# A change to a kernel

A Trainium2 kernel in Tile for eight cores. Each change is traced through the code before it is run; then its result is given, and at the end why.

## The inputs

From the reference program:

~~~python
kernel_name = 'mk_prb_d1_jaxref_r8_2a11e2'
_drawn_inputs = setup_float32
def setup_float32(seed: int=0):
    np.random.seed(seed)
    _w = jnp.asarray
    def _L0_attn_setup():
        import jax, jax.numpy as jnp
        import numpy as np
        NUM_HEADS = 16
        def _rope_tables(seq_len, head_dim, dtype):
            pos = jnp.arange(seq_len, dtype=jnp.float32)
            inv = jnp.power(10000.0, -2.0 * jnp.arange(head_dim // 2, dtype=jnp.float32) / head_dim)
            ang = pos[:, None] * inv[None, :]
            cos = jnp.repeat(jnp.cos(ang), 2, axis=-1).astype(dtype)
            sin = jnp.repeat(jnp.sin(ang), 2, axis=-1).astype(dtype)
            return (cos[None, None], sin[None, None])
        def _rotate_half_interleaved(x):
            x2 = jnp.stack([-x[..., 1::2], x[..., ::2]], axis=-1)
            return x2.reshape(x.shape)
        key = jax.random.key(0)
        k0, k1, k2, k3 = jax.random.split(key, 4)
        B, N, C = (2, 256, 128)
        s = 1.0 / np.sqrt(C)
        return {'x': jax.random.normal(k0, (B, N, C), dtype=jnp.float32), 'Wq': jax.random.normal(k1, (C, C), dtype=jnp.float32) * s, 'Wk': jax.random.normal(k2, (C, C), dtype=jnp.float32) * s, 'Wv': jax.random.normal(k3, (C, C), dtype=jnp.float32) * s}
    _L0_attn_in = _L0_attn_setup()
    def _L0_ffn_setup():
        import jax, jax.numpy as jnp
        import numpy as np
        B, S, E, H, NE, TOP_K = (4, 256, 128, 256, 8, 2)
        key = jax.random.key(0)
        ks = jax.random.split(key, 5)
        s = 0.02
        return {'x': jax.random.normal(ks[0], (B, S, E), jnp.float32), 'w1': jax.random.normal(ks[1], (NE, E, H), jnp.float32) * s, 'b1': jnp.zeros((NE, H), jnp.float32), 'w2': jax.random.normal(ks[2], (NE, H, H), jnp.float32) * s, 'b2': jnp.zeros((NE, H), jnp.float32), 'w3': jax.random.normal(ks[3], (NE, H, E), jnp.float32) * s, 'b3': jnp.zeros((NE, E), jnp.float32), 'gate_w': jax.random.normal(ks[4], (E, NE), jnp.float32) * s, 'gate_b': jnp.zeros((NE,), jnp.float32)}
    _L0_ffn_in = _L0_ffn_setup()
    _d = {'L0_attn_x': _L0_attn_in['x'], 'L0_attn_Wq': _L0_attn_in['Wq'], 'L0_attn_Wk': _L0_attn_in['Wk'], 'L0_attn_Wv': _L0_attn_in['Wv'], 'L0_ffn_w1': _L0_ffn_in['w1'], 'L0_ffn_b1': _L0_ffn_in['b1'], 'L0_ffn_w2': _L0_ffn_in['w2'], 'L0_ffn_b2': _L0_ffn_in['b2'], 'L0_ffn_w3': _L0_ffn_in['w3'], 'L0_ffn_b3': _L0_ffn_in['b3'], 'L0_ffn_gate_w': _L0_ffn_in['gate_w'], 'L0_ffn_gate_b': _L0_ffn_in['gate_b']}
    _x0 = _d['L0_attn_x']
    _d['L0_attn_x'] = jax.random.normal(jax.random.fold_in(jax.random.key(0), 1), (4, 1024, 128), dtype=_x0.dtype)
    del _x0
    return _d
def setup_float32(seed=0):
    import zlib
    import numpy as np
    out = dict(_drawn_inputs(seed))
    spreads = {'L0_ffn_b1': (0.0, 0.8),
     'L0_ffn_b2': (0.0, 0.8),
     'L0_ffn_b3': (0.0, 0.333),
     'L0_ffn_gate_b': (0.0, 0.47)}
    factors = {'L0_ffn_w1': 8.0, 'L0_ffn_w2': 8.0, 'L0_ffn_w3': 8.0, 'L0_ffn_gate_w': 2.893}
    for name, (base, spread) in spreads.items():
        noise = np.random.default_rng([zlib.crc32(name.encode()), seed]).standard_normal(out[name].shape)
        drawn = base * np.exp(spread * noise) if base else spread * noise
        out[name] = jnp.asarray(drawn.astype(out[name].dtype))
    for name, factor in factors.items():
        out[name] = (out[name] * factor).astype(out[name].dtype)
    return out
def setup_inputs():
    return {k: jnp.asarray(v).astype(jnp.bfloat16) for k, v in setup_float32(0).items()}
~~~

## The kernel

This version passes the check below.

~~~python
import contextlib
import numpy as np
import ml_dtypes
from concourse import mybir
import concourse.bass as bass
ACTF = mybir.ActivationFunctionType
ALU = mybir.AluOpType
AX = mybir.AxisListType
F32 = mybir.dt.float32
BF = mybir.dt.bfloat16
XA = (("core_a", "core_b"), None, None)
NH, D, C, NE, HID = 16, 8, 128, 8, 256
BS, NB = 64, 24
NS = BS * NB
HS = NS // 2
I32 = mybir.dt.int32
I16 = mybir.dt.int16
def input_shard_spec():
    return {"L0_attn_x": XA}
def _consts():
    bf = ml_dtypes.bfloat16
    inv = np.power(10000.0, -2.0 * np.arange(4, dtype=np.float32) / 8).astype(np.float32)
    freq = inv[(np.arange(128) % 8) // 2]
    tab = np.zeros((128, 2, 2, 512), np.float32)
    col = np.arange(512)
    tok = (col % 128) * 4 + col // 128
    for h in range(2):
        ang = ((h * 512 + tok).astype(np.float32)[None, :] * freq[:, None]).astype(np.float32)
        tab[:, 0, h] = np.cos(ang)
        tab[:, 1, h] = np.sin(ang)
    ident = np.eye(128, dtype=np.float32)
    mask = np.zeros((128, 4), np.float32)
    mask[np.arange(128), (np.arange(128) % 32) // 8] = 1.0
    cb = np.zeros((128, 272), np.float32)
    cb[:, 0:128] = ident
    cb[:, 128:256] = np.arange(128)[:, None] < np.arange(128)[None, :]
    e = np.arange(8)
    cb[0:8, 256:264] = BS * (e[:, None] < e[None, :])
    cb[0:8, 264:272] = e[:, None] <= e[None, :]
    return tab.astype(bf), cb.astype(bf), mask
def kernel(tc, ins, outs):
    with contextlib.ExitStack() as ctx:
        _body(ctx, tc, ins, outs)
def _body(ctx, tc, ins, outs):
    nc = tc.nc
    tab_np, idb_np, mask_np = _consts()
    tab_d = nc.inline_tensor(tab_np, name="rope_tab")
    idb_d = nc.inline_tensor(idb_np, name="ident_bf")
    mask_d = nc.inline_tensor(mask_np, name="mask_f32")
    x = ins["L0_attn_x"]
    out = outs[0]
    wp = ctx.enter_context(tc.sbuf_pool(name="w", bufs=1))
    sp = ctx.enter_context(tc.sbuf_pool(name="s", bufs=2))
    every = wp.tile([128, 8, 512], BF, name="every")
    fin = wp.tile([128, 4, C], BF, name="fin")
    with contextlib.ExitStack() as c2:
        c2.enter_context(tc.manual_schedule())
        _compute(c2, tc, ins, x, wp, sp, fin, tab_d, idb_d, mask_d)
    with tc.collective(replica_groups=[list(range(8))], shared_outs=[every[:]], sems=1) as cc:
        (recv,) = cc.sems
        cc.remote_dma_broadcast_einops(every[:], fin[:].rearrange("p i c -> p (i c)"), remote_sem=recv, repeat="R p f -> S p R f")
        cc.wait_inc(recv, 16, acquire=[every[:]])
    nc.sync.dma_start(out=out[:, :, :].rearrange("b (h p i) c -> p (b h) (i c)", h=2, i=4), in_=every[:])
def _compute(ctx, tc, ins, x, wp, sp, fin, tab_d, idb_d, mask_d):
    nc = tc.nc
    V, A, T, G = nc.vector, nc.scalar, nc.tensor, nc.gpsimd
    pp = ctx.enter_context(tc.psum_pool(name="ps", bufs=1))
    def mtile(shape, dt, name):
        return pp.tile(shape, dt, tag="M", bufs=1, name=name)
    def stile(name):
        return pp.tile([128, 3, 512], F32, tag="S", bufs=2, name=name)
    xin = wp.tile([128, 2, 4, C], BF, name="xin")
    wqkv = wp.tile([128, 3, C], BF, name="wqkv")
    cb = wp.tile([128, 272], BF, name="cb")
    idb, tri, tri8 = cb[:, 0:128], cb[:, 128:256], cb[0:8, 256:272]
    tab = wp.tile([128, 2, 2, 512], BF, name="tab")
    mask = wp.tile([128, 4], F32, name="mask")
    wall = wp.tile([128, NE, 1024], BF, name="wall")
    gw = wp.tile([128, NE], BF, name="gw")
    b12 = wp.tile([128, 2, HID], BF, name="b12")
    gb = wp.tile([128, NE], BF, name="gb")
    b3 = wp.tile([NE, C], BF, name="b3")
    nc.sync.dma_start(out=xin[:], in_=x[0, :, :].rearrange("(h p i) c -> p h i c", h=2, i=4))
    A.dma_start(out=wqkv[:, 0, :], in_=ins["L0_attn_Wq"][:, :])
    nc.sync.dma_start(out=wqkv[:, 1, :], in_=ins["L0_attn_Wk"][:, :])
    A.dma_start(out=cb[:], in_=idb_d[:, :])
    nc.sync.dma_start(out=tab[:], in_=tab_d[:, :, :, :])
    A.dma_start(out=wqkv[:, 2, :], in_=ins["L0_attn_Wv"][:, :])
    G.dma_start(out=mask[:], in_=mask_d[:, :])
    half_v = V.partition_id() % 2
    G.dma_start(out=gw[:], in_=ins["L0_ffn_gate_w"][:, :])
    V.memset(b12[:], 0.0)
    G.dma_start(out=b12[0:NE, 0, :], in_=ins["L0_ffn_b1"][:, :])
    G.dma_start(out=b12[0:NE, 1, :], in_=ins["L0_ffn_b2"][:, :])
    G.dma_start(out=gb[:], in_=ins["L0_ffn_gate_b"][None, :].to_broadcast([128, NE]))
    G.dma_start(out=b3[:], in_=ins["L0_ffn_b3"][:, :])
    nc.sync.dma_start(out=wall[:, :, 0:256], in_=ins["L0_ffn_w1"][:, :, :].rearrange("e c h -> c e h"))
    for k in range(2):
        nc.sync.dma_start(out=wall[:, :, 256 + k * 256:512 + k * 256], in_=ins["L0_ffn_w2"][:, k * 128:(k + 1) * 128, :].rearrange("e h m -> h e m"))
    for k in range(2):
        nc.sync.dma_start(out=wall[:, :, 768 + k * 128:896 + k * 128], in_=ins["L0_ffn_w3"][:, k * 128:(k + 1) * 128, :].rearrange("e h c -> h e c"))
    ones = wp.tile([128, 128], BF, name="ones")
    eps = wp.tile([128, 1], F32, name="eps")
    warm = wp.tile([128, 1], F32, name="warm")
    V.memset(eps[:], 1e-5)
    V.memset(warm[:], 1.0)
    V.memset(ones[:], 1.0)
    A.activation(warm[:], warm[:], ACTF.Sqrt)
    vaug = wp.tile([128, 8, NH, 32], BF, name="vaug")
    io8 = wp.tile([128, NE], F32, name="io8")
    V.memset(vaug[:].bitcast(mybir.dt.uint32), 0)
    G.memset(vaug[:, :, :, D:D + 1], 1.0)
    G.iota(io8[:], pattern=[[1, NE]], base=0, channel_multiplier=0, allow_small_or_imprecise_dtypes=True)
    ioS = wp.tile([128, NS], I16, name="ioS")
    G.iota(ioS[:], pattern=[[1, NS]], base=0, channel_multiplier=0, allow_small_or_imprecise_dtypes=True)
    ioB = wp.tile([1, NB], F32, name="ioB")
    G.iota(ioB[:], pattern=[[1, NB]], base=0, channel_multiplier=0, allow_small_or_imprecise_dtypes=True)
    xnT = wp.tile([128, 1024], BF, name="xnT")
    xo = [wp.tile([128, 4, C], BF, name=f"xo{h}") for h in range(2)]
    st = [wp.tile([128, 4, 6], F32, name=f"st{h}") for h in range(2)]
    mv = [wp.tile([128, 4, 2], F32, name=f"mv{h}") for h in range(2)]
    sd = [wp.tile([128, 4], F32, name=f"sd{h}") for h in range(2)]
    rs = [wp.tile([128, 4], F32, name=f"rs{h}") for h in range(2)]
    nm = [wp.tile([128, 4], F32, name=f"nm{h}") for h in range(2)]
    xn = [wp.tile([128, 4, C], BF, name=f"xn{h}") for h in range(2)]
    def ln_stats(h):
        V.tensor_copy(xo[h][:], xin[:, bass.ds(half_v if h == 0 else 1 - half_v, 1), :, :].rearrange("p o i c -> p (o i) c"))
        for i in range(4):
            V.bn_stats(out=st[h][:, i, :], in_=xo[h][:, i, :])
        for i in range(4):
            V.bn_aggr(out=mv[h][:, i, :], in_=st[h][:, i, :])
        A.activation(sd[h][:], mv[h][:, :, 1], ACTF.Sqrt, bias=eps[:])
    def ln_rstd(h):
        V.reciprocal(rs[h][:], sd[h][:])
        V.scalar_tensor_tensor(out=nm[h][:], in0=mv[h][:, :, 0], scalar=-1.0, in1=rs[h][:], op0=ALU.mult, op1=ALU.mult)
    def ln_apply(h, i, eng):
        if eng is A:
            A.activation(xn[h][:, i, :], xo[h][:, i, :], ACTF.Identity, scale=rs[h][:, i:i + 1], bias=nm[h][:, i:i + 1])
        else:
            eng.tensor_scalar(out=xn[h][:, i, :], in0=xo[h][:, i, :], scalar1=rs[h][:, i:i + 1], scalar2=nm[h][:, i:i + 1], op0=ALU.mult, op1=ALU.add)
    wps = mtile([128, 3, C], BF, "wps")
    for k in range(3):
        T.transpose(wps[:, k, :], wqkv[:, k, :], idb)
    wt = wp.tile([128, 3, C], BF, name="wt")
    wr = wp.tile([128, 2, C // 2, 2], BF, name="wr")
    ln_stats(0)
    A.activation(wt[:], wps[:], ACTF.Copy)
    wtp = wt[:, 0:2, :].rearrange("p k (j t) -> p k j t", t=2)
    G.tensor_scalar(out=wr[:, :, :, 0], in0=wtp[:, :, :, 1], scalar1=-1.0, scalar2=None, op0=ALU.mult)
    G.tensor_copy(wr[:, :, :, 1], wtp[:, :, :, 0])
    wrf = wr[:].rearrange("p k j t -> p k (j t)")
    ln_rstd(0)
    tp = pp.tile([128, 512], BF, tag="PV", name="tp")
    for i in range(4):
        ln_apply(0, i, V if i % 2 == 0 else A)
    for i in range(4):
        T.transpose(tp[:, i * 128:(i + 1) * 128], xn[0][:, i, :], idb)
    V.tensor_copy(xnT[:, 0:256], tp[:, 0:256])
    A.activation(xnT[:, 256:512], tp[:, 256:512], ACTF.Copy)
    ln_stats(1)
    A.activation(warm[:], warm[:], ACTF.Exp)
    qT = wp.tile([128, 512], BF, name="qT")
    kT = wp.tile([128, 1024], BF, name="kT")
    qm = wp.tile([128, 4, 512], BF, name="qm")
    def tabs(h, c0, n):
        return tab[:, :, bass.ds(half_v if h == 0 else 1 - half_v, 1), c0:c0 + n].rearrange("p a o t -> p (a o) t")
    def qmask(h, eng):
        eng.tensor_scalar(out=qm[:, h, :], in0=qT[:], scalar1=mask[:, h:h + 1], scalar2=None, op0=ALU.mult)
    su = [stile("su0"), stile("su1")]
    for k in range(2):
        for a, w in ((0, wt), (1, wrf)):
            T.matmul(su[k][:, a, :], lhsT=w[:, k, :], rhs=xnT[:, 0:512], start=True, stop=True)
    tpx = su[0][:, 2, :].bitcast(BF)
    for i in range(4):
        T.transpose(tpx[:, i * 128:(i + 1) * 128], xo[0][:, i, :], idb)
    xT = wp.tile([128, 512], BF, name="xT")
    A.activation(xT[:], tpx[:, 0:512], ACTF.Copy)
    rt = sp.tile([128, 2, 512], BF, name="rt")
    V.tensor_tensor(out=rt[:], in0=su[0][:, 0:2, :], in1=tabs(0, 0, 512), op=ALU.mult)
    V.tensor_tensor(out=qT[:], in0=rt[:, 0, :], in1=rt[:, 1, :], op=ALU.add)
    ln_rstd(1)
    for i in range(4):
        ln_apply(1, i, A)
    qmask(0, V)
    for c0 in (0, 256):
        rt = sp.tile([128, 2, 512], BF, name="rt")
        V.tensor_tensor(out=rt[:, :, 0:256], in0=su[1][:, 0:2, c0:c0 + 256], in1=tabs(0, c0, 256), op=ALU.mult)
        V.tensor_tensor(out=kT[:, c0:c0 + 256], in0=rt[:, 0, 0:256], in1=rt[:, 1, 0:256], op=ALU.add)
    for j in range(1, 4):
        qmask(j, G)
    vp = mtile([128, 4, C], F32, "vp")
    def vproj(q, vp):
        for t in range(4):
            kt = 4 * q + t
            T.matmul(vp[:, t, :], lhsT=xnT[:, kt * 128:(kt + 1) * 128], rhs=wt[:, 2, :], start=(t == 0), stop=(t == 3), skip_group_check=True)
    vproj(0, vp)
    gps = su[1][:, 2, 0:40].rearrange("p (i e) -> p i e", e=NE)
    for i in range(4):
        T.matmul(gps[:, i, :], lhsT=xT[:, i * 128:(i + 1) * 128], rhs=gw[:], start=(i == 0), stop=False, skip_group_check=True)
    T.matmul(gps[:, 4, :], lhsT=ones[:], rhs=gw[:], start=False, stop=True, skip_group_check=True)
    lgr = wp.tile([128, 5, NE], F32, name="lgr")
    A.activation(lgr[:], gps, ACTF.Copy)
    A.activation(vaug[:, 0:4, :, 0:D], vp[:].rearrange("p t (h d) -> p t h d", d=D), ACTF.Copy)
    slots = {}
    def at(n):
        def deco(f):
            slots.setdefault(n, []).append(f)
            return f
        return deco
    rk = wp.tile([128, 2, 512], BF, name="rk")
    @at(0)
    def _():
        tp = mtile([128, 512], BF, "tp1")
        for i in range(4):
            T.transpose(tp[:, i * 128:(i + 1) * 128], xn[1][:, i, :], idb)
        V.tensor_copy(xnT[:, 512:1024], tp[:])
    for a in range(2):
        @at(1 + a)
        def _(a=a):
            kp = mtile([128, 512], F32, "kp")
            T.matmul(kp[:], lhsT=(wt, wrf)[a][:, 1, :], rhs=xnT[:, 512:1024], start=True, stop=True)
            V.tensor_tensor(out=rk[:, a, :], in0=kp[:], in1=tabs(1, 0, 512)[:, a, :], op=ALU.mult)
            if a == 1:
                V.tensor_tensor(out=kT[:, 512:1024], in0=rk[:, 0, :], in1=rk[:, 1, :], op=ALU.add)
    @at(3)
    def _():
        vp = mtile([128, 4, C], F32, "vp1")
        vproj(1, vp)
        V.tensor_copy(vaug[:, 4:8, :, 0:D], vp[:].rearrange("p t (h d) -> p t h d", d=D))
    def bc(ap, n):
        return ap.rearrange("p (i o) -> p i o", o=1).to_broadcast([128, 4, n])
    def be(ap):
        return ap.rearrange("p (o e) -> p o e", o=1).to_broadcast([128, 4, NE])
    lg = wp.tile([128, 4, NE], F32, name="lg")
    gt = wp.tile([128, 4, NE], F32, name="gt")
    oh = wp.tile([128, 2, 4, NE], F32, name="oh")
    m8 = wp.tile([128, 4, 8], F32, name="m8")
    i8 = wp.tile([128, 4, 8], mybir.dt.uint32, name="i8")
    i8f = wp.tile([128, 4, 2], F32, name="i8f")
    gx = wp.tile([128, 4, NE + 2], F32, name="gx")
    mb = wp.tile([128, 4, NE], BF, name="mb")
    mpre = wp.tile([128, 5, NE], BF, name="mpre")
    @at(0)
    def _():
        V.tensor_tensor(out=gt[:], in0=be(lgr[:, 4, :]), in1=bc(mv[0][:, :, 0], NE), op=ALU.mult)
        V.tensor_tensor(out=gt[:], in0=lgr[:, 0:4, :], in1=gt[:], op=ALU.subtract)
        V.tensor_tensor(out=gt[:], in0=gt[:], in1=bc(rs[0][:], NE), op=ALU.mult)
        V.tensor_tensor(out=lg[:], in0=gt[:], in1=be(gb[:]), op=ALU.add)
    @at(1)
    def _():
        for i in range(4):
            V.max(out=m8[:, i, :], in_=lg[:, i, :])
        for i in range(4):
            V.max_index(out=i8[:, i, :], in_max=m8[:, i, :], in_values=lg[:, i, :])
        V.tensor_copy(i8f[:], i8[:, :, 0:2])
    @at(2)
    def _():
        for k in range(2):
            V.tensor_tensor(out=oh[:, k], in0=be(io8[:]), in1=i8f[:, :, k:k + 1].to_broadcast([128, 4, NE]), op=ALU.is_equal)
        V.tensor_tensor(out=mb[:], in0=oh[:, 0], in1=oh[:, 1], op=ALU.add)
        V.memset(mpre[:, 0, :], 0.0)
        for i in range(4):
            V.tensor_tensor(out=mpre[:, i + 1, :], in0=mpre[:, i, :], in1=mb[:, i, :], op=ALU.add)
    @at(4)
    def _():
        V.tensor_tensor(out=gx[:, :, 0:NE], in0=lg[:], in1=m8[:, :, 0:1].to_broadcast([128, 4, NE]), op=ALU.subtract)
        V.tensor_tensor(out=gx[:, :, NE:NE + 2], in0=m8[:, :, 0:2], in1=m8[:, :, 0:1].to_broadcast([128, 4, 2]), op=ALU.subtract)
    rk8 = wp.tile([128, 4, NE], F32, name="rk8")
    nbf = wp.tile([NE, 1], BF, name="nbf")
    nbb = wp.tile([NE, 128], BF, name="nbb")
    @at(4)
    def _():
        rp = mtile([128, 40], F32, "rp")
        T.matmul(rp[:, 0:32], lhsT=tri, rhs=mb[:].rearrange("p i e -> p (i e)"), start=True, stop=False, skip_group_check=True)
        T.matmul(rp[:, 0:32], lhsT=ones[:], rhs=mpre[:, 0:4, :].rearrange("p i e -> p (i e)"), start=False, stop=False, skip_group_check=True)
        T.matmul(rp[0:NE, 32:33], lhsT=mpre[:, 4, :], rhs=ones[:, 0:1], start=False, stop=True, skip_group_check=True)
        ni = wp.tile([NE, 1], I32, name="ni")
        V.tensor_scalar(out=ni[:], in0=rp[0:NE, 32:33], scalar1=float(BS - 1), scalar2=None, op0=ALU.add)
        V.tensor_scalar(out=ni[:], in0=ni[:], scalar1=6, scalar2=None, op0=ALU.logical_shift_right)
        V.tensor_copy(nbf[:], ni[:])
        V.tensor_copy(nbb[:], nbf[:].to_broadcast([NE, 128]))
        V.tensor_copy(rk8[:], rp[:, 0:32].rearrange("p (i e) -> p i e", e=NE))
    posf = wp.tile([128, 2, 4], F32, name="posf")
    posi = wp.tile([128, 2, 4], I32, name="posi")
    eoh = wp.tile([128, NS], BF, name="eoh")
    ebi = wp.tile([1, NB], I32, name="ebi")
    bcol = wp.tile([128, 2], F32, name="bcol")
    br = wp.tile([128, 16], F32, name="br")
    V.memset(bcol[:], 0.0)
    @at(5)
    def _():
        bp = mtile([128, 18], F32, "bp")
        T.matmul(bp[:, 0:16], lhsT=nbb[:], rhs=tri8, start=True, stop=False, skip_group_check=True)
        T.matmul(bp[0:NE, 16:17], lhsT=tri8[:, 0:NE], rhs=nbf[:], start=False, stop=False, skip_group_check=True)
        T.matmul(bp[0:NE, 17:18], lhsT=tri8[:, NE:16], rhs=nbf[:], start=False, stop=True, skip_group_check=True)
        V.tensor_copy(br[:], bp[:, 0:16])
        V.tensor_copy(bcol[0:NE, 0:1], bp[0:NE, 16:17])
        V.tensor_scalar(out=bcol[0:NE, 1:2], in0=bp[0:NE, 17:18], scalar1=float(BS), scalar2=None, op0=ALU.mult)
        eb = wp.tile([1, NB, NE], F32, name="eb")
        V.tensor_tensor(out=eb[:], in0=br[0:1, 8:16].rearrange("p (o e) -> p o e", o=1).to_broadcast([1, NB, NE]), in1=ioB[:].rearrange("p (b o) -> p b o", o=1).to_broadcast([1, NB, NE]), op=ALU.is_le)
        ebs = wp.tile([1, NB], F32, name="ebs")
        V.reduce_sum(out=ebs[:], in_=eb[:], axis=AX.X)
        V.tensor_scalar(out=ebi[:], in0=ebs[:], scalar1=float(NE - 1), scalar2=None, op0=ALU.min)
    wblk = wp.tile([128, NB, 1024], BF, name="wblk")
    @at(6)
    def _():
        V.tensor_tensor(out=rk8[:], in0=rk8[:], in1=be(br[:, 0:NE]), op=ALU.add)
        pk = wp.tile([128, 2, 4, NE], F32, name="pk")
        for k in range(2):
            V.tensor_tensor(out=pk[:, k], in0=oh[:, k], in1=rk8[:], op=ALU.mult)
        V.reduce_sum(out=posf[:], in_=pk[:], axis=AX.X)
        V.tensor_copy(posi[:], posf[:])
        for b0 in range(0, NB, 8):
            _, ev = nc.values_load_multi_w_load_instructions(ebi[0:1, b0:b0 + 8], engines=[mybir.EngineType.SP], min_val=0, max_val=NE - 1, skip_runtime_bounds_check_because="the expert index is a clamped count of at most NE - 1")
            for b in range(8):
                nc.sync.dma_start(out=wblk[:, b0 + b, :], in_=wall[:, bass.ds(ev[b], 1), :].rearrange("p o f -> p (o f)"))
        ef = wp.tile([128, NS], BF, name="ef")
        G.tensor_scalar(out=ef[:], in0=ioS[:], scalar1=bcol[:, 0:1], scalar2=None, op0=ALU.is_ge)
        el = wp.tile([128, NS], BF, name="el")
        G.tensor_scalar(out=el[:], in0=ioS[:], scalar1=bcol[:, 1:2], scalar2=None, op0=ALU.is_lt)
        G.tensor_tensor(out=eoh[:], in0=ef[:], in1=el[:], op=ALU.mult)
    xs = wp.tile([128, NS], BF, name="xs")
    for c in range(3):
        ohc = wp.tile([128, 4, 512], BF, name=f"ohc{c}")
        @at(12 + 4 * c)
        def _(c=c, ohc=ohc):
            xp = mtile([128, 512], F32, "xp")
            for i in range(4):
                T.matmul(xp[:], lhsT=xn[0][:, i, :], rhs=ohc[:, i, :], start=(i == 0), stop=(i == 3))
            V.tensor_copy(xs[:, c * 512:(c + 1) * 512], xp[:])
        for i in range(4):
            @at(7 + 4 * c + i)
            def _(c=c, i=i, ohc=ohc):
                it = ioS[:, c * 512:(c + 1) * 512]
                V.tensor_scalar(out=ohc[:, i, :], in0=it, scalar1=posf[:, 0, i:i + 1], scalar2=None, op0=ALU.is_equal)
                V.scalar_tensor_tensor(out=ohc[:, i, :], in0=it, scalar=posf[:, 1, i:i + 1], in1=ohc[:, i, :], op0=ALU.is_equal, op1=ALU.add)
    hid = {}
    def moe_mm(l, h):
        S = stile("hp")
        fl = S[:].rearrange("p b t -> p (b t)")
        bt = b12[:, l, :]
        for c0, c1 in ((0, 512), (512, 768), (768, 1024), (1024, 1536)):
            m, s0 = c0 // HS, c0 % HS
            T.matmul(fl[:, c0:c1], lhsT=bt[:, m * 128:(m + 1) * 128], rhs=eoh[:, h * HS + s0:h * HS + s0 + c1 - c0], start=(c0 % 512 == 0), stop=False, skip_group_check=True)
        for m in range(2):
            for bl in range(NB // 2):
                b = h * (NB // 2) + bl
                c0 = m * HS + bl * BS
                end = (c0 + BS) % 512 == 0
                if l == 0:
                    T.matmul(fl[:, c0:c0 + BS], lhsT=wblk[:, b, m * 128:(m + 1) * 128], rhs=xs[:, b * BS:(b + 1) * BS], start=False, stop=end, skip_group_check=True)
                else:
                    for k in range(2):
                        T.matmul(fl[:, c0:c0 + BS], lhsT=wblk[:, b, 256 + k * 256 + m * 128:384 + k * 256 + m * 128], rhs=hid[0, h][:, k, bl * BS:(bl + 1) * BS], start=False, stop=end and k == 1, skip_group_check=True)
        return S
    def moe_act(l, h, S):
        t = wp.tile([128, 2, HS], BF, name=f"hid{l}{h}")
        A.activation(t[:].rearrange("p k s -> p (k s)"), S[:].rearrange("p b t -> p (b t)"), ACTF.Gelu)
        hid[l, h] = t
    acc = wp.tile([128, 4, C], F32, name="acc")
    att = wp.tile([128, 4, C], F32, name="att")
    ysb = wp.tile([128, NS // 128, C], BF, name="ysb")
    yd = nc.dram_tensor("y_rows", [NS, C], BF)
    ysel = wp.tile([128, 2, 4, C], BF, name="ysel")
    gw2 = wp.tile([128, 4, 2], F32, name="gw2")
    done = []
    def j_of(t, j):
        return t[:].rearrange("p i (g j d) -> p i g j d", g=4, j=4)[:, :, :, j, :]
    def gate_weights():
        gs = wp.tile([128, 4], F32, name="gs")
        V.reduce_sum(out=gs[:], in_=gx[:, :, 0:NE], axis=AX.X)
        V.reciprocal(gs[:], gs[:])
        V.tensor_tensor(out=gw2[:], in0=gx[:, :, NE:NE + 2], in1=bc(gs[:], 2), op=ALU.mult)
    MOE_AT = 23
    for r in range(3):
        @at(MOE_AT + 2 + r)
        def l3(r=r):
            yp = mtile([128, 4, C], F32, "yp")
            for t in range(4):
                T.matmul(yp[:, t, :], lhsT=eoh[0:NE, (4 * r + t) * 128:(4 * r + t + 1) * 128], rhs=b3[:], start=(t == 0), stop=False, skip_group_check=True)
            for t in range(4):
                for u in range(2):
                    b = 2 * (4 * r + t) + u
                    h, bl = divmod(b, NB // 2)
                    for k in range(2):
                        T.matmul(yp[u * 64:u * 64 + 64, t, :], lhsT=hid[1, h][:, k, bl * BS:(bl + 1) * BS], rhs=wblk[:, b, 768 + k * 128:896 + k * 128], start=False, stop=(t == 3 and k == 1), skip_group_check=True)
            V.tensor_copy(ysb[:, 4 * r:4 * r + 4, :], yp[:])
            if r == 2:
                nc.sync.dma_start(out=yd[:, :].rearrange("(t p) c -> p t c", p=128), in_=ysb[:])
                for i in range(4):
                    for k in range(2):
                        G.indirect_dma_start(out=ysel[:, k, i, :], out_offset=None, in_=yd[:, :], in_offset=bass.IndirectOffsetOnAxis(ap=posi[:, k, i:i + 1], axis=0))
    @at(MOE_AT + 17)
    def combine():
        for i in range(4):
            V.scalar_tensor_tensor(out=acc[:, i, :], in0=ysel[:, 0, i, :], scalar=gw2[:, i, 0:1], in1=xo[0][:, i, :], op0=ALU.mult, op1=ALU.add)
            V.scalar_tensor_tensor(out=acc[:, i, :], in0=ysel[:, 1, i, :], scalar=gw2[:, i, 1:2], in1=acc[:, i, :], op0=ALU.mult, op1=ALU.add)
        for j in list(done):
            V.tensor_tensor(out=j_of(fin, j), in0=j_of(att, j), in1=j_of(acc, j), op=ALU.add)
        done.append("all")
    blocks = [(j, kt, g) for j in range(4) for kt in range(8) for g in range(4)]
    groups = [blocks[i:i + 3] for i in range(0, len(blocks), 3)]
    pv, ots, todo, late = {}, {}, [], []
    def do_pv(final=False):
        first = True
        while todo:
            n, (j, kt, g), pt = todo[0]
            if j not in pv:
                if not first and not final:
                    return
                pv[j] = pp.tile([128, 512], F32, tag="PV", name="pv")
            first = False
            todo.pop(0)
            T.matmul(pv[j][32 * g:32 * g + 32, :], lhsT=vaug[:, kt, 4 * g + j, :], rhs=pt[:, n, :], start=(kt == 0), stop=(kt == 7))
            if kt == 7 and g == 3:
                ot = sp.tile([128, 512], BF, name="ot")
                V.tensor_copy(ot[:], pv[j][:])
                late.append((j, ot))
    def finish(j, ot):
        op = mtile([128, 4, 4, 32], BF, "op")
        for i in range(4):
            T.transpose(op[:, i, :, :].rearrange("p g d -> p (g d)"), ot[:, i * 128:(i + 1) * 128], idb)
        rc = sp.tile([128, 4, 4], F32, name="rc")
        V.reciprocal(rc[:], op[:, :, :, D])
        tm = sp.tile([128, 4, 4, D], F32, name="tm")
        dst = tm[:] if "all" in done else j_of(att, j)
        V.tensor_tensor(out=dst, in0=op[:, :, :, 0:D], in1=rc[:].rearrange("p i (g o) -> p i g o", o=1).to_broadcast([128, 4, 4, D]), op=ALU.mult)
        if "all" in done:
            V.tensor_tensor(out=j_of(fin, j), in0=tm[:], in1=j_of(acc, j), op=ALU.add)
        else:
            done.append(j)
    units = groups[:MOE_AT] + [(0, 0), (0, 1), (1, 0), (1, 1)] + groups[MOE_AT:]
    sps = {}
    def do_s(n):
        if n >= len(units):
            return
        if len(units[n]) == 2 and units[n][0] in (0, 1):
            sps[n] = moe_mm(*units[n])
            return
        sps[n] = stile("sps")
        for m, (j, kt, g) in enumerate(units[n]):
            T.matmul(sps[n][:, m, :], lhsT=kT[32 * g:32 * g + 32, kt * 128:(kt + 1) * 128], rhs=qm[32 * g:32 * g + 32, j, :], start=True, stop=True)
    do_s(0)
    do_s(1)
    for n, grp in enumerate(units):
        is_moe = len(grp) == 2 and grp[0] in (0, 1)
        fl = list(late)
        if is_moe:
            if n == MOE_AT:
                A.activation(gx[:], gx[:], ACTF.Exp)
                gate_weights()
            moe_act(*grp, sps[n])
        else:
            pt = sp.tile([128, 3, 512], BF, name="pt", bufs=4)
            L = len(grp)
            A.activation(pt[:, 0:L, :], sps[n][:, 0:L, :], ACTF.Exp, scale=D ** -0.5)
            todo.extend((m, b, pt) for m, b in enumerate(grp))
        do_s(n + 2)
        do_pv()
        for a in fl:
            late.remove(a)
            finish(*a)
        for f in slots.pop(n, []):
            f()
    do_pv(True)
    assert not slots, sorted(slots)
    for a in late:
        finish(*a)
~~~

## The check

Each version is built for the chip and then run in the instruction-level simulator with its race detector on. The run must end, and the outputs must be finite and agree with the reference within bounds. A version can fail by a data race, a semaphore race, a deadlock, NaN or inf, wrong values, a read of memory that it has not written, or a refusal by the build. The simulator fills memory that was never written with NaN and refuses most reads of bytes that still belong to an earlier tile. Tile gives a tile its slot at its first write; tiles of one tag take their slots in the order in which the code first writes them, while other ready work may be reordered; a deadlock over slots is found when the kernel is built.

## Change 1, to the kernel above

~~~diff
--- before.py
+++ after.py
@@ -31,12 +31,15 @@
     ident = np.eye(128, dtype=np.float32)
     mask = np.zeros((128, 4), np.float32)
     mask[np.arange(128), (np.arange(128) % 32) // 8] = 1.0
-    cb = np.zeros((128, 272), np.float32)
+    cb = np.zeros((128, 272 + 256), np.float32)
     cb[:, 0:128] = ident
     cb[:, 128:256] = np.arange(128)[:, None] < np.arange(128)[None, :]
     e = np.arange(8)
     cb[0:8, 256:264] = BS * (e[:, None] < e[None, :])
     cb[0:8, 264:272] = e[:, None] <= e[None, :]
+    for g in range(4):
+        cb[0:8, 272 + 32 * g:280 + 32 * g] = BS * (e[:, None] < e[None, :])
+        cb[0:8, 400 + 32 * g:408 + 32 * g] = BS * (e[:, None] <= e[None, :])
     return tab.astype(bf), cb.astype(bf), mask
 def kernel(tc, ins, outs):
     with contextlib.ExitStack() as ctx:
@@ -71,7 +74,7 @@
         return pp.tile([128, 3, 512], F32, tag="S", bufs=2, name=name)
     xin = wp.tile([128, 2, 4, C], BF, name="xin")
     wqkv = wp.tile([128, 3, C], BF, name="wqkv")
-    cb = wp.tile([128, 272], BF, name="cb")
+    cb = wp.tile([128, 528], BF, name="cb")
     idb, tri, tri8 = cb[:, 0:128], cb[:, 128:256], cb[0:8, 256:272]
     tab = wp.tile([128, 2, 2, 512], BF, name="tab")
     mask = wp.tile([128, 4], F32, name="mask")
@@ -81,17 +84,19 @@
     gb = wp.tile([128, NE], BF, name="gb")
     b3 = wp.tile([NE, C], BF, name="b3")
     nc.sync.dma_start(out=xin[:], in_=x[0, :, :].rearrange("(h p i) c -> p h i c", h=2, i=4))
-    A.dma_start(out=wqkv[:, 0, :], in_=ins["L0_attn_Wq"][:, :])
+    half_a = A.partition_id() % 2
+    nc.sync.dma_start(out=wqkv[:, 0, :], in_=ins["L0_attn_Wq"][:, :])
     nc.sync.dma_start(out=wqkv[:, 1, :], in_=ins["L0_attn_Wk"][:, :])
-    A.dma_start(out=cb[:], in_=idb_d[:, :])
+    nc.sync.dma_start(out=cb[:], in_=idb_d[:, :])
     nc.sync.dma_start(out=tab[:], in_=tab_d[:, :, :, :])
-    A.dma_start(out=wqkv[:, 2, :], in_=ins["L0_attn_Wv"][:, :])
+    nc.sync.dma_start(out=wqkv[:, 2, :], in_=ins["L0_attn_Wv"][:, :])
     G.dma_start(out=mask[:], in_=mask_d[:, :])
     half_v = V.partition_id() % 2
     G.dma_start(out=gw[:], in_=ins["L0_ffn_gate_w"][:, :])
     V.memset(b12[:], 0.0)
-    G.dma_start(out=b12[0:NE, 0, :], in_=ins["L0_ffn_b1"][:, :])
-    G.dma_start(out=b12[0:NE, 1, :], in_=ins["L0_ffn_b2"][:, :])
+    for g in range(4):
+        nc.sync.dma_start(out=b12[32 * g:32 * g + NE, 0, :], in_=ins["L0_ffn_b1"][:, :])
+        nc.sync.dma_start(out=b12[32 * g:32 * g + NE, 1, :], in_=ins["L0_ffn_b2"][:, :])
     G.dma_start(out=gb[:], in_=ins["L0_ffn_gate_b"][None, :].to_broadcast([128, NE]))
     G.dma_start(out=b3[:], in_=ins["L0_ffn_b3"][:, :])
     nc.sync.dma_start(out=wall[:, :, 0:256], in_=ins["L0_ffn_w1"][:, :, :].rearrange("e c h -> c e h"))
@@ -123,10 +128,13 @@
     rs = [wp.tile([128, 4], F32, name=f"rs{h}") for h in range(2)]
     nm = [wp.tile([128, 4], F32, name=f"nm{h}") for h in range(2)]
     xn = [wp.tile([128, 4, C], BF, name=f"xn{h}") for h in range(2)]
+    def half(h, v):
+        return xin[:, bass.ds(v if h == 0 else 1 - v, 1), :, :].rearrange("p o i c -> p (o i) c")
     def ln_stats(h):
-        V.tensor_copy(xo[h][:], xin[:, bass.ds(half_v if h == 0 else 1 - half_v, 1), :, :].rearrange("p o i c -> p (o i) c"))
-        for i in range(4):
-            V.bn_stats(out=st[h][:, i, :], in_=xo[h][:, i, :])
+        xh = half(h, half_v)
+        for i in range(4):
+            V.bn_stats(out=st[h][:, i, :], in_=xh[:, i, :])
+        A.activation(xo[h][:], half(h, half_a), ACTF.Copy)
         for i in range(4):
             V.bn_aggr(out=mv[h][:, i, :], in_=st[h][:, i, :])
         A.activation(sd[h][:], mv[h][:, :, 1], ACTF.Sqrt, bias=eps[:])
@@ -150,13 +158,14 @@
     G.tensor_copy(wr[:, :, :, 1], wtp[:, :, :, 0])
     wrf = wr[:].rearrange("p k j t -> p k (j t)")
     ln_rstd(0)
-    tp = pp.tile([128, 512], BF, tag="PV", name="tp")
+    tps = [pp.tile([128, 256], BF, tag="PV", name="tpa"), mtile([128, 256], BF, "tpb")]
     for i in range(4):
         ln_apply(0, i, V if i % 2 == 0 else A)
-    for i in range(4):
-        T.transpose(tp[:, i * 128:(i + 1) * 128], xn[0][:, i, :], idb)
-    V.tensor_copy(xnT[:, 0:256], tp[:, 0:256])
-    A.activation(xnT[:, 256:512], tp[:, 256:512], ACTF.Copy)
+    for i in (0, 2, 1, 3):
+        T.transpose(tps[i % 2][:, (i // 2) * 128:(i // 2 + 1) * 128], xn[0][:, i, :], idb)
+    xv = xnT[:, 0:512].rearrange("p (u v t) -> p v u t", u=2, v=2)
+    V.tensor_copy(xv[:, 0], tps[0][:].rearrange("p (u t) -> p u t", u=2))
+    A.activation(xv[:, 1], tps[1][:].rearrange("p (u t) -> p u t", u=2), ACTF.Copy)
     ln_stats(1)
     A.activation(warm[:], warm[:], ACTF.Exp)
     qT = wp.tile([128, 512], BF, name="qT")
@@ -170,36 +179,41 @@
     for k in range(2):
         for a, w in ((0, wt), (1, wrf)):
             T.matmul(su[k][:, a, :], lhsT=w[:, k, :], rhs=xnT[:, 0:512], start=True, stop=True)
-    tpx = su[0][:, 2, :].bitcast(BF)
+    tpx = pp.tile([128, 512], BF, tag="PV", name="tpx")
     for i in range(4):
         T.transpose(tpx[:, i * 128:(i + 1) * 128], xo[0][:, i, :], idb)
     xT = wp.tile([128, 512], BF, name="xT")
-    A.activation(xT[:], tpx[:, 0:512], ACTF.Copy)
+    A.activation(xT[:], tpx[:], ACTF.Copy)
+    def krope(c0, c1):
+        rt = sp.tile([128, 2, 512], BF, name="rtk")
+        n = c1 - c0
+        V.tensor_tensor(out=rt[:, :, 0:n], in0=su[1][:, 0:2, c0:c1], in1=tabs(0, c0, n), op=ALU.mult)
+        return lambda: V.tensor_tensor(out=kT[:, c0:c1], in0=rt[:, 0, 0:n], in1=rt[:, 1, 0:n], op=ALU.add)
     rt = sp.tile([128, 2, 512], BF, name="rt")
     V.tensor_tensor(out=rt[:], in0=su[0][:, 0:2, :], in1=tabs(0, 0, 512), op=ALU.mult)
+    kadd = krope(0, 128)
     V.tensor_tensor(out=qT[:], in0=rt[:, 0, :], in1=rt[:, 1, :], op=ALU.add)
+    kadd()
+    qmask(0, V)
+    kadd = krope(128, 512)
     ln_rstd(1)
+    kadd()
     for i in range(4):
-        ln_apply(1, i, A)
-    qmask(0, V)
-    for c0 in (0, 256):
-        rt = sp.tile([128, 2, 512], BF, name="rt")
-        V.tensor_tensor(out=rt[:, :, 0:256], in0=su[1][:, 0:2, c0:c0 + 256], in1=tabs(0, c0, 256), op=ALU.mult)
-        V.tensor_tensor(out=kT[:, c0:c0 + 256], in0=rt[:, 0, 0:256], in1=rt[:, 1, 0:256], op=ALU.add)
+        ln_apply(1, i, V if i % 2 == 0 else A)
     for j in range(1, 4):
         qmask(j, G)
+    gps = mtile([128, 5, NE], F32, "gps")
+    for i in range(4):
+        T.matmul(gps[:, i, :], lhsT=xT[:, i * 128:(i + 1) * 128], rhs=gw[:], start=(i == 0), stop=False, skip_group_check=True)
+    T.matmul(gps[:, 4, :], lhsT=ones[:], rhs=gw[:], start=False, stop=True, skip_group_check=True)
+    lgr = wp.tile([128, 5, NE], F32, name="lgr")
+    A.activation(lgr[:], gps[:], ACTF.Copy)
     vp = mtile([128, 4, C], F32, "vp")
     def vproj(q, vp):
         for t in range(4):
             kt = 4 * q + t
             T.matmul(vp[:, t, :], lhsT=xnT[:, kt * 128:(kt + 1) * 128], rhs=wt[:, 2, :], start=(t == 0), stop=(t == 3), skip_group_check=True)
     vproj(0, vp)
-    gps = su[1][:, 2, 0:40].rearrange("p (i e) -> p i e", e=NE)
-    for i in range(4):
-        T.matmul(gps[:, i, :], lhsT=xT[:, i * 128:(i + 1) * 128], rhs=gw[:], start=(i == 0), stop=False, skip_group_check=True)
-    T.matmul(gps[:, 4, :], lhsT=ones[:], rhs=gw[:], start=False, stop=True, skip_group_check=True)
-    lgr = wp.tile([128, 5, NE], F32, name="lgr")
-    A.activation(lgr[:], gps, ACTF.Copy)
     A.activation(vaug[:, 0:4, :, 0:D], vp[:].rearrange("p t (h d) -> p t h d", d=D), ACTF.Copy)
     slots = {}
     def at(n):
@@ -208,21 +222,21 @@
             return f
         return deco
     rk = wp.tile([128, 2, 512], BF, name="rk")
-    @at(0)
+    @at(-1)
     def _():
         tp = mtile([128, 512], BF, "tp1")
         for i in range(4):
             T.transpose(tp[:, i * 128:(i + 1) * 128], xn[1][:, i, :], idb)
         V.tensor_copy(xnT[:, 512:1024], tp[:])
     for a in range(2):
-        @at(1 + a)
+        @at(a)
         def _(a=a):
             kp = mtile([128, 512], F32, "kp")
             T.matmul(kp[:], lhsT=(wt, wrf)[a][:, 1, :], rhs=xnT[:, 512:1024], start=True, stop=True)
             V.tensor_tensor(out=rk[:, a, :], in0=kp[:], in1=tabs(1, 0, 512)[:, a, :], op=ALU.mult)
             if a == 1:
                 V.tensor_tensor(out=kT[:, 512:1024], in0=rk[:, 0, :], in1=rk[:, 1, :], op=ALU.add)
-    @at(3)
+    @at(2)
     def _():
         vp = mtile([128, 4, C], F32, "vp1")
         vproj(1, vp)
@@ -286,16 +300,14 @@
     ebi = wp.tile([1, NB], I32, name="ebi")
     bcol = wp.tile([128, 2], F32, name="bcol")
     br = wp.tile([128, 16], F32, name="br")
-    V.memset(bcol[:], 0.0)
     @at(5)
     def _():
         bp = mtile([128, 18], F32, "bp")
         T.matmul(bp[:, 0:16], lhsT=nbb[:], rhs=tri8, start=True, stop=False, skip_group_check=True)
-        T.matmul(bp[0:NE, 16:17], lhsT=tri8[:, 0:NE], rhs=nbf[:], start=False, stop=False, skip_group_check=True)
-        T.matmul(bp[0:NE, 17:18], lhsT=tri8[:, NE:16], rhs=nbf[:], start=False, stop=True, skip_group_check=True)
+        T.matmul(bp[:, 16:17], lhsT=cb[0:8, 272:400], rhs=nbf[:], start=False, stop=False, skip_group_check=True)
+        T.matmul(bp[:, 17:18], lhsT=cb[0:8, 400:528], rhs=nbf[:], start=False, stop=True, skip_group_check=True)
         V.tensor_copy(br[:], bp[:, 0:16])
-        V.tensor_copy(bcol[0:NE, 0:1], bp[0:NE, 16:17])
-        V.tensor_scalar(out=bcol[0:NE, 1:2], in0=bp[0:NE, 17:18], scalar1=float(BS), scalar2=None, op0=ALU.mult)
+        V.tensor_copy(bcol[:], bp[:, 16:18])
         eb = wp.tile([1, NB, NE], F32, name="eb")
         V.tensor_tensor(out=eb[:], in0=br[0:1, 8:16].rearrange("p (o e) -> p o e", o=1).to_broadcast([1, NB, NE]), in1=ioB[:].rearrange("p (b o) -> p b o", o=1).to_broadcast([1, NB, NE]), op=ALU.is_le)
         ebs = wp.tile([1, NB], F32, name="ebs")
@@ -322,12 +334,15 @@
     xs = wp.tile([128, NS], BF, name="xs")
     for c in range(3):
         ohc = wp.tile([128, 4, 512], BF, name=f"ohc{c}")
-        @at(12 + 4 * c)
-        def _(c=c, ohc=ohc):
-            xp = mtile([128, 512], F32, "xp")
-            for i in range(4):
-                T.matmul(xp[:], lhsT=xn[0][:, i, :], rhs=ohc[:, i, :], start=(i == 0), stop=(i == 3))
-            V.tensor_copy(xs[:, c * 512:(c + 1) * 512], xp[:])
+        box = []
+        for i in range(4):
+            @at(9 + 4 * c + i)
+            def _(c=c, i=i, ohc=ohc, box=box):
+                if i == 0:
+                    box.append(mtile([128, 512], F32, "xp"))
+                T.matmul(box[0][:], lhsT=xn[0][:, i, :], rhs=ohc[:, i, :], start=(i == 0), stop=(i == 3))
+                if i == 3:
+                    V.tensor_copy(xs[:, c * 512:(c + 1) * 512], box[0][:])
         for i in range(4):
             @at(7 + 4 * c + i)
             def _(c=c, i=i, ohc=ohc):
@@ -339,9 +354,10 @@
         S = stile("hp")
         fl = S[:].rearrange("p b t -> p (b t)")
         bt = b12[:, l, :]
-        for c0, c1 in ((0, 512), (512, 768), (768, 1024), (1024, 1536)):
+        for g, (c0, c1) in enumerate(((0, 512), (1024, 1536), (512, 768), (768, 1024))):
             m, s0 = c0 // HS, c0 % HS
-            T.matmul(fl[:, c0:c1], lhsT=bt[:, m * 128:(m + 1) * 128], rhs=eoh[:, h * HS + s0:h * HS + s0 + c1 - c0], start=(c0 % 512 == 0), stop=False, skip_group_check=True)
+            r = slice(32 * g, 32 * g + 32)
+            T.matmul(fl[:, c0:c1], lhsT=bt[r, m * 128:(m + 1) * 128], rhs=eoh[r, h * HS + s0:h * HS + s0 + c1 - c0], start=(c0 % 512 == 0), stop=False, skip_group_check=True)
         for m in range(2):
             for bl in range(NB // 2):
                 b = h * (NB // 2) + bl
@@ -355,7 +371,9 @@
         return S
     def moe_act(l, h, S):
         t = wp.tile([128, 2, HS], BF, name=f"hid{l}{h}")
-        A.activation(t[:].rearrange("p k s -> p (k s)"), S[:].rearrange("p b t -> p (b t)"), ACTF.Gelu)
+        fl = S[:].rearrange("p b t -> p (b t)")
+        for k in range(2):
+            A.activation(t[:, k, :], fl[:, k * HS:(k + 1) * HS], ACTF.Gelu)
         hid[l, h] = t
     acc = wp.tile([128, 4, C], F32, name="acc")
     att = wp.tile([128, 4, C], F32, name="att")
@@ -442,9 +460,11 @@
             T.matmul(sps[n][:, m, :], lhsT=kT[32 * g:32 * g + 32, kt * 128:(kt + 1) * 128], rhs=qm[32 * g:32 * g + 32, j, :], start=True, stop=True)
     do_s(0)
     do_s(1)
+    for f in slots.pop(-1):
+        f()
     for n, grp in enumerate(units):
         is_moe = len(grp) == 2 and grp[0] in (0, 1)
-        fl = list(late)
+        fl = list(late) if n > 20 else []
         if is_moe:
             if n == MOE_AT:
                 A.activation(gx[:], gx[:], ACTF.Exp)
~~~

### Trace

1. The diff, hunk by hunk.
- `_consts` and `cb`: width 272 becomes 528, with two 128-column tables repeating an 8x8 pattern every 32 columns.
- DMAs: the weight and constant loads move from `A` to `nc.sync`. `b12` gets eight loads, rows `32*g` to `32*g+7`. `half_a` is new.
- `ln_stats`: `bn_stats` reads `xin`, and ScalarE fills `xo`.
- `tp` splits into `tpa` (tag PV) and `tpb` (tag M).
- `tpx` moves to PV, `krope` replaces the key loop, and `gps` moves to tag M.
- Slots: `tp1` goes to -1, `kp` to 0 and 1, `vp1` to 2.
- `bcol`: its memset is removed and all 128 rows come from `bp`.
- `xp`: one matmul per slot, `9 + 4*c + i`.
- `moe_mm`: the four bias matmuls use rows `32*g` to `32*g+31` and a new column order.
- `moe_act`: two Gelus. Loop: `slots.pop(-1)`, and `late` is held until n > 20.

2. Constants and loads. `cb` is 528 wide in the array and in the tile. `V.memset(b12[:], 0.0)` precedes the eight loads in program order and overlaps their bytes, so Tile orders them. Rows 8 to 31 of each quadrant keep the zeros. This closes.

3. Does anyone read `xo[h]` before ScalarE writes it? `A.activation(xo[h][:], half(h, half_a), ACTF.Copy)` writes all of [128,4,128] before `ln_apply` and the transposes. The index uses ScalarE's own `half_a`, while the VectorE reads use `half_v`. Both give the partition id modulo 2, so both select the same half.

4. Slots of tags M and PV before the loop. M is first written by `wps`, `tpb`, `gps`, `vp`, `tp1`, in that order, and the readers are `wt`, `xv[:, 1]`, `lgr`, the `vaug` copy and the `xnT` copy. Each reader is issued before the next first write, and none waits on a later M tile. PV goes `tpa`, `tpx`, `pv[0]`, read by `xv[:, 0]`, `xT` and `ot`. No cycle forms. The view `xv` indexes token blocks u*2+v. `tpa` holds i = 0, 2 and lands at v = 0, and `tpb` holds i = 1, 3 and lands at v = 1, which is the old layout.

5. Keys. `krope(0, 128)` and `krope(128, 512)` cover 512 columns, with n = 128 and 384 inside a 512-wide `rtk`. Two calls meet two buffers. `do_s(0)` uses kt = 0 only. Block 16 is the first with kt = 4; it lies in group 5, issued by `do_s` at n = 3, after slot 1 has written `kT[:, 512:1024]`. `vp1` at slot 2 precedes the PV work of group 5. The removed reuse of bank 2 of `su` leaves that bank simply unused.

6. Is the M slot free while `xp` is held open across slots? For c = 0 it is held from n = 9 to 12, for c = 1 from 13 to 16, and for c = 2 from 17 to 20. Within an iteration `finish` runs before the slots, and `fl = list(late) if n > 20 else []` keeps its `op` tile out until n = 21. `rp` and `bp` are at 4 and 5, and `l3` is at 25 to 27. Matmul i at 9+4c+i reads `ohc[:, i]` written at 7+4c+i. The last `xs` copy is at n = 20 and `moe_mm(0, 0)` is issued at n = 21. The held `ot` of j = 0 appears near n = 10 and that of j = 1 near n = 21, so two buffers suffice.

7. `bcol` and `eoh`. For row 32g+e the two matmuls give the block start and end times 64, which bf16 holds exactly in the table. Rows with a zero table column give start 0 and end 0, so `ef` is 1, `el` is 0 and `eoh` is 0. `bcol[:]` is written whole from `bp[:, 16:18]`, and the first `bp` matmul, with start set, covers all four quadrants. The removed memset is not missed.

8. The `moe_mm` bias matmuls, by hand, for any l and h:
- g = 0: columns 0 to 512, bank 0, array rows 0 to 31, start set.
- g = 1: columns 1024 to 1536, bank 2, rows 32 to 63, start set.
- g = 2: columns 512 to 768, bank 1, rows 64 to 95, start set.
- g = 3: columns 768 to 1024, bank 1, rows 96 to 127, start clear.

Values: each row group holds the full one-hot and bias copy, so the sums agree. `start=(c0 % 512 == 0)` still marks each bank's first matmul in issue order.

9. Can g = 2 and g = 3 write bank 1 at once? Both outputs cover all 128 partitions, so every quadrant is shared. Their operands start at partitions 64 and 96, which makes them different row tiles. The Trainium skill (TensorE page) says matmuls in distinct row groups run concurrently, with starts about 4 ns apart. Each streams 256 columns, over 100 ns, so they overlap.

10. Does anything order them? Both are on `T`, both write the same `S` tile, and nothing stands between them but g = 3's weight load, which may overlap when row groups differ. Queue order between two TensorE instructions is all Tile supplies, and across row tiles that is not enough. The Trainium skill (PSUM page) says different row tiles may not access one bank at the same time, that software must keep them apart, and that such writes raise the collision error at four or more fp32 columns. Disjoint columns do not help, since the rule goes by bank and quadrant. In the earlier code all four used `b12` and `eoh` over all 128 rows, hence one row tile. This suspicion does not close.

11. Other row-tiled neighbours. The attention matmuls with `32 * g` rows each write their own bank `sps[n][:, m, :]`. The block matmuls after the bias use all rows and so overlap every row group. The PV matmuls are column tiles in separate quadrants, which may share a bank.

12. `moe_act`. The first Gelu reads columns 0 to 767, touching banks 0 and 1. It is issued after all of TensorE's writes to that tile, and Tile's bank-level dependencies cover bank 1. This closes. SBUF grows by about 4.5 KiB on a total near 186 KiB, below 208.

13. Weighing. Steps 2 to 7 and 12 give no failure and no wrong value. Step 10 leaves two back-to-back TensorE writes from row tiles 64 and 96 in bank 1, on each of the four `moe_mm` calls, first reached at n = 21. The forecast is a PSUM bank conflict reported as a race; the remaining doubt is whether the detector separates row tiles.

Verdict before the run: it fails with a data race (chance of passing: 17 in 100).

### Result

The version failed with a data race.

~~~text
concourse.bass_interp.WorkerRaceCondition: Worker process crashed during simulation: 1 (exit code 1), 2 (exit code 1), 3 (exit code 1), 4 (exit code 1), 5 (exit code 1), 6 (exit code 1), 7 (exit code 1), 8 (exit code 1)
Worker 1 raised bass_rust.PsumBankConflict: PSUM bank conflict (core 0): PE WRITE(hp_692) and the earlier PE WRITE(hp_692) both use PSUM bank 6, partitions 0-31, and nothing orders them: the earlier instruction is PE instruction #374 and engine PE is only synchronized with PE instructions through #346. PSUM collision: two Tensor Engine matmuls from different row tiles (stationary operands at SBUF partitions 64 and 96, tiling mode 32x128) write the same PSUM bank quadrant (partitions 0-127 and 0-127) without ordering. The PE array runs different row tiles of one tiling mode concurrently; on trn [cut]
Prior Instruction I-695 :  PE Matmult out=[dt.float32@hp_692_set+512:[[1536, 128], [1, 256]]] in=[dt.bfloat16@eoh_284_set+98816:[[1536, 32], [1, 256]], dt.bfloat16@b12_114_set+32768:[[512, 32], [1, 128]]] start_tensor_calc=True stop_tensor_calc=False tile_size=(32, 128) tile_position=(64, 0) ldweights=False  layer=timed_kernel
Current Instruction I-696 :  PE Matmult out=[dt.float32@hp_692_set+768:[[1536, 128], [1, 256]]] in=[dt.bfloat16@eoh_284_set+147456:[[1536, 32], [1, 256]], dt.bfloat16@b12_114_set+49280:[[512, 32], [1, 128]]] start_tensor_calc=False stop_tensor_calc=False tile_size=(32, 128) tile_position=(96, 0) ldweights=False  layer=timed_kernel
Prior Instruction Traceback:
File "kernel.py", line 46, in kernel
_body(ctx, tc, ins, outs)
File "kernel.py", line 61, in _body
_compute(c2, tc, ins, x, wp, sp, fin, tab_d, idb_d, mask_d)
File "kernel.py", line 478, in _compute
do_s(n + 2)
~~~

## Trying a fix

Step 10 already found this: the prior I-695 is g = 2 (tile_position 64, hp_692 offset 512) and the current I-696 is g = 3 (tile_position 96, offset 768), both in bank 6. Bank 1 of the tile needs one row tile for both halves.

~~~diff
--- before.py
+++ after.py
@@ -357,5 +357,5 @@
         for g, (c0, c1) in enumerate(((0, 512), (1024, 1536), (512, 768), (768, 1024))):
             m, s0 = c0 // HS, c0 % HS
-            r = slice(32 * g, 32 * g + 32)
+            r = slice(32 * min(g, 2), 32 * min(g, 2) + 32)
             T.matmul(fl[:, c0:c1], lhsT=bt[r, m * 128:(m + 1) * 128], rhs=eoh[r, h * HS + s0:h * HS + s0 + c1 - c0], start=(c0 % 512 == 0), stop=False, skip_group_check=True)
         for m in range(2):
~~~

Both 256-column matmuls now start at partition 64, so queue order suffices, with start still set first. Rows 64 to 95 hold a full bias and one-hot copy, so sums agree. The three row tiles left write banks 0, 2 and 1. The four `moe_mm` calls share the line. No space is added. The remaining risk is a later fault hidden so far: full-row matmuls following 32-row ones in a bank, or the code after n = 21. Chance of passing: 88 in 100.

The patched version passed the check.

The run confirms that the two bank 1 writes no longer collide, and no second fault shows; the patched version was not run on a chip. The patch cures the fault, because both writes now share one row tile. It gives up the overlap of g = 2 with g = 3, and leaves the `b12` and `eoh` copies from row 96 unread. All four `moe_mm` calls use the mended line; no other place needs it.

## Why change 1 failed

The rule comes from the Trainium skill's PSUM page: different row tiles may not write one bank × quadrant at once, and software must keep them apart. Before the change, all four bias matmuls took all 128 rows of `b12` and `eoh`, so queue order was enough. A chip would be harmed as well: the page measured error 1004 for such writes at four or more fp32 columns.

The trace in hindsight. The forecast was right. Steps 9 and 10 decided it, and the message settles step 13's doubt whether the detector separates row tiles. The patched version's pass supports the verdict of steps 2 to 7 and 12, that nothing else fails.

Step 6 is right in "The held `ot` of j = 0 appears near n = 10 and that of j = 1 near n = 21": block 31 is in group 10 and block 63 in group 21, and the MOE units begin only at n = 23. Step 12's "about 4.5 KiB" holds: `cb` adds 512 bytes and the two `rtk` buffers 4096. Its "near 186 KiB" is wrong: the printed tiles of the failing version add up to about 186,800 bytes a partition, which is near 182 KiB and still below 208.

To carry over. When a change splits matmuls into 32-row groups to run them side by side, list for each the row tile, tiling mode, PSUM bank and output quadrants; two different row tiles of one tiling mode on one bank and quadrant need an ordering beyond the TensorE queue.
